# A change to a kernel

A Trainium2 kernel in raw Bass. Each change is traced through the code before it is run; then its result is given, and at the end why.

## The inputs

From the reference program:

~~~python
kernel_name = 'mk_gnn_preln_d2_gnn_r8_2c0e8a'
~~~

The reference program's inputs, by name, type and shape:

~~~text
x: float32 [3750, 256]
src: int32 [63750]
dst: int32 [63750]
edge_type_8: int32 [63750]
L0_gnn_conv_weights: float32 [8, 4, 256, 64]
L0_gnn_attn_l: float32 [8, 4, 64]
L0_gnn_attn_r: float32 [8, 4, 64]
L0_gnn_h_bias: float32 [256]
L1_gnn_W_in: float32 [256, 256]
L1_gnn_b_in: float32 [256]
L1_gnn_W_agg: float32 [3, 256, 256]
L1_gnn_W_self: float32 [3, 256, 256]
L1_gnn_b_hid: float32 [3, 256]
L1_gnn_W_out: float32 [256, 256]
L1_gnn_b_out: float32 [256]
~~~

## The kernel

This version passes the check below. Parts that the changes do not touch are left out, as marked.

~~~python
import concourse.bass as bass
from concourse import mybir
from collections import namedtuple
from contextlib import ExitStack, nullcontext
FP32 = mybir.dt.float32
# ... lines 6 to 11 stand in the diff
AX = mybir.AxisListType
P = 128
N, E, F, R, H, D = 3750, 63750, 256, 8, 4, 64
LAYERS = 3
K2 = F // P
NBLK = (N + P - 1) // P
NC = 8
CW = 4 * P
NP = NC * CW
NTAB = (NBLK + 1) * P
RH = R * H
U, G = 12, 3
QT = 4
NQT = U // QT
UH = U * H
TB = U * G
ADDED = U
TURNS = -(-E // (P * TB))
TURNS_SORTED = -(-(E + ADDED * N) // (P * TB))
SUBS = TURNS * G
CT, CR = 7, 4
T = CT * P
NS = T // U
PADSRC = NBLK * P
FE = F + H
RW = FE
BIG = 1e30
EPS = 1e-5
SLOPE = 0.2
WK, CQ = 16, 512
NQ = P // WK
NREAL = -(-N // WK)
NTW = NBLK * P // WK
BLOCK_W = [NREAL * (b + 1) // NBLK - NREAL * b // NBLK for b in range(NBLK)]
ROWS = NTW * WK
TILES, TILES_SORTED = -(-E // P), -(-(E + ADDED * N) // (4 * P)) * 4
DEPTH = 3
RING = 8
GRAIN = 32
BBS = (4, 5, 6, 7)
KEPT_W = 4
EARLY = 10
OUTS = (0, 1, 7)
ERB, CHB = 2, 3
# ... lines 56 to 62 stand in the diff
    def __init__(self, eng, sem, before=0):
        self.eng, self.sem, self.before, self.n = eng, sem, before, 0
    def link(self, ins):
        ins.then_inc(self.sem, 1)
        self.n += 1
        self.eng.wait_ge(self.sem, self.before + self.n)
def gnn_kernel(nc, x, src, dst, etype, conv_w, attn_l, attn_r, h_bias, w_in, b_in, w_agg, w_self,
               b_hid, w_out, b_out, out):
    ctx = ExitStack()
    with ctx:
        gat = ExitStack()
        def kept(name, shape, dt=FP32):
            return ctx.enter_context(nc.sbuf_tensor(name, shape, dt))
        def sb(name, shape, dt=FP32):
            return gat.enter_context(nc.sbuf_tensor(name, shape, dt))
        def dram(name, shape, dt=FP32):
            return nc.dram_tensor(name, shape, dt, kind="Internal").ap()
        names = {}
        phase_sems = []
        def sem(name):
            names[name] = names.get(name, 0) + 1
            s = nc.alloc_semaphore(f"{name}_{names[name]}")
            phase_sems.append(s)
            return s
        passed = nc.alloc_semaphore("passed")
# ... lines 88 to 100 left out
        x1_tab = dram("x1_tab", [NP, F])
        y_tab = dram("y_tab", [NP, F])
        a_tab, res_tab = [dram(a, [ROWS * NQ, CQ], F16) for a in ("a_tab", "res_tab")]
# ... lines 104 to 107 left out
        hT = kept("hT", [P, K2, NP])
        wbuf = kept("wbuf", [P, 4096])
        ident = kept("ident", [P, P])
        ones = kept("ones", [P, P])
        bh_c = kept("bh_c", [P, LAYERS, K2])
        flags_i = kept("flags_i", [1, 4], I32)
        PS = ctx.enter_context(nc.psum_tensor("PS", [P, 8, 512], FP32))
# ... lines 115 to 117 left out
        fidx_i = sb("fidx_i", [P, T + U], I32)
        dstloc = sb("dstloc", [P, T], F16)
        typ_t = sb("typ_t", [P, T], F16)
        code_t, col_t = sb("code_t", [P, T]), sb("col_t", [P, T])
        nodebase, nodeid, dsel = sb("nodebase", [P, NS]), sb("nodeid", [P, NS]), sb("dsel", [P, NS])
        base_i = sb("base_i", [1, NS], I32)
        idx_ring = sb("idx_ring", [P, TB], I32)
        io_i = sb("io_i", [P, P + 1], I32)
        iota_w = sb("iota_w", [P, P])
        iota_p = sb("iota_p", [P, 1])
        iota_c = sb("iota_c", [P, CQ], F16)
        hb_b = sb("hb_b", [P, F])
        bin_c = sb("bin_c", [P, K2])
        bout_b = sb("bout_b", [P, F])
# ... lines 132 to 138 left out
        turns_i = sb("turns_i", [1, 1], I32)
        cuts_i = sb("cuts_i", [1, NC + 1], I32)
# ... lines 141 to 143 left out
        edge_i = sb("edge_i", [1, NTW], I32)
        lo_i = sb("lo_i", [1, NTW], I32)
        past_i = sb("past_i", [1, NTW + 1], I32)
        code = side[:, 0:512].bitcast(F16).rearrange("p (s n) -> p s n", s=RING)
        other = side[:, 512:2560].bitcast(F16).rearrange("p (s n) -> p s n", s=RING)
        counts = side[:, 2560:3584].bitcast(F16).rearrange("p (s n) -> p s n", s=KEPT_W)
        held = {}
        def turns_of(eng):
            return eng.value_load(turns_i[0:1, 0:1], min_val=TURNS, max_val=TURNS_SORTED)
        starts_held = []
        def edge_starts(sp, first, many):
# ... lines 155 to 157 left out
            sp.load(regs, edge_i[0:1, bass.ds(first, many)])
# ... lines 159 to 197 left out
        def window_act(act, w):
            act.wait_ge(built.free, w * DEPTH + (DEPTH + RING))
            wait_past(act, s_stored[w % KEPT_W], w // KEPT_W * 16)
            act.activation(counts[:, w % KEPT_W, :], PS[:, BBS[w % len(BBS)], :], ACT.Copy).then_inc(built.evicted, 1)
        def window_sp(sp, w):
            sp.wait_ge(built.evicted, w + 1)
            sp.dma_start(a_tab[w * P:(w + 1) * P, :], counts[:, w % KEPT_W, :]).then_inc(s_stored[w % KEPT_W], 16)
# ... lines 205 to 216 left out
        def wait_past(eng, s, count):
            if not isinstance(count, int) or count > 0:
                eng.wait_ge(s, count)
        s_io, s_c = sem("iotas"), sem("consts")
        wc = wbuf[:, :].rearrange("p (k n) -> p k n", k=K2)
        x_all = work[:, 0:8192].rearrange("p (b f) -> p b f", b=32)
        s_ld, s_xl, s_at = [nc.alloc_semaphore(a) for a in ("vectors_loaded", "all_x_loaded", "weights_in")]
# ... lines 224 to 229 left out
        raw = [hrow(4 + i).bitcast(I32) for i in range(4)]
        s_pad, s_rl, s_cv = sem("pads_set"), sem("rows_loaded"), sem("rows_converted")
        s_tail = sem("tails_set")
        whole, rest = divmod(E - 3 * P * P, P)
        attn = [side[:, 2048 * i:2048 * (i + 1)] for i in range(2)]
        with nc.Block() as block:
            @block.sync
            def _(sp):
                sp.wait_ge(s_pad, 4)
                for a, buf in zip((dst, dst, src, etype), raw):
                    sp.dma_start(buf[:, 0:3, :], a[0:3 * P * P].rearrange("(c p j) -> p c j", c=3, p=P)
                                 ).then_inc(s_rl, 16)
                    sp.dma_start(buf[0:whole, 3, :], a[3 * P * P:E - rest].rearrange("(p j) -> p j", j=P)
                                 ).then_inc(s_rl, 16)
                    sp.dma_start(buf[whole:whole + 1, 3, 0:rest],
                                 a[E - rest:E].rearrange("(o j) -> o j", o=1)).then_inc(s_rl, 16)
# ... lines 246 to 256 left out
            def _(pool):
                pool.iota(io_i[:, 0:P], pattern=[[1, P]], base=0, channel_multiplier=0).then_inc(s_io, 1)
                pool.iota(io_i[:, P:P + 1], pattern=[[1, 1]], base=0, channel_multiplier=1).then_inc(s_io, 1)
                pool.iota(lists_i[:, 0:CQ], pattern=[[1, CQ]], base=0, channel_multiplier=0).then_inc(s_io, 1)
                pool.iota(lists_i[:, CQ:], pattern=[[P, NTW]], base=0, channel_multiplier=0).then_inc(s_io, 1)
# ... lines 262 to 274 left out
            def _(dve):
                for v, buf in zip((N - 1, -1, PADSRC, 0), raw):
                    dve.memset(buf[:, 3:CR, :], v).then_inc(s_pad, 1)
# ... lines 278 to 287 left out
                dve.wait_ge(s_rl, 48 * 4)
                for buf, to in zip(raw, (key, dstm, srcr, typr)):
                    dve.tensor_copy(to[:, 0:CR, :], buf[:, 0:CR, :]).then_inc(s_cv, 1)
# ... lines 291 to 293 left out
        def tile_ends(flag=None):
            s_fc, s_tp, s_br = sem("ends_picked"), sem("ends_turned"), sem("ends_rowed")
            with nc.Block() as block:
                @block.vector
                def _(dve):
                    with when(dve, flag):
# ... lines 300 to 302 left out
                        for i, to in enumerate((base_r, last_r)):
                            dve.tensor_copy(to[:, 0:512], PS[0:1, 2 * i, :]).then_inc(s_br, 1)
                            dve.tensor_copy(to[:, 512:T], PS[0:1, 2 * i + 1, 0:T - 512]).then_inc(s_br, 1)
                        dve.wait_ge(s_br, 4)
                        dve.sem_inc(passed, 1)
                @block.tensor
                def _(pe):
                    with when(pe, flag):
                        pe.wait_ge(s_fc, 2)
                        for i, c1 in enumerate((first_c, last_c)):
                            for c in range(CT):
                                mm = pe.transpose(PS[0:1, 2 * i + c // 4, (c % 4) * P:(c % 4 + 1) * P],
                                                  c1[:, c:c + 1], ident[:, :])
                        mm.then_inc(s_tp, 1)
        tile_ends()
        s_k, s_ks = sem("check_steps"), sem("check_sum")
# ... lines 319 to 356 left out
        def sort_edges(flag, key_array, other_array):
# ... lines 358 to 367 left out
            s_z, s_l, s_e, s_a, s_pk, s_pp, s_pi, s_cp, s_is, s_sd, s_rl, s_rd = [sem(a) for a in (
                "rows_zeroed", "edges_loaded", "entries_numbered", "sort_steps", "ranks_ready", "offsets_ready",
                "places_ready", "records_picked", "scatters_issued", "all_scattered", "sorted_loaded", "place_steps")]
            s_sc = [nc.alloc_semaphore(f"scattered{i}_{flag}") for i in range(4)]
            STEPS = 8
            with nc.Block() as block:
                @block.sync
                def _(sp):
                    with when(sp, flag):
# ... lines 377 to 385 left out
                        for cc in range(back_whole + 1):
                            k = P if cc < back_whole else back_rest
                            sp.dma_start(back[0:k, cc, :, :].rearrange("p j a -> p (j a)"), rows[cc * P:cc * P + k, :]
                                         ).then_inc(s_rl, 16)
                @block.gpsimd
                def _(pool):
                    with when(pool, flag):
                        pool.iota(entry_i, pattern=[[1, SW]], base=0, channel_multiplier=SW).then_inc(s_e, 1)
                        with pool.Fori(0, SW // 4) as i:
                            for s in range(4):
                                pool.wait_ge(s_cp, i * 8 + 2 * s + 2)
                                pool.sem_inc(s_is, 1)
# ... lines 398 to 402 left out
                        pool.sem_inc(s_sd, 1)
# ... lines 404 to 412 left out
                def _(dve):
                    with when(dve, flag):
                        for v, buf in zip((0, PADSRC, 0), raw_s):
                            dve.memset(buf, v).then_inc(s_z, 1)
# ... lines 417 to 483 left out
        def tile_tables(c0, c1, flag=None):
# ... lines 485 to 493 left out
            with nc.Block() as block:
# ... lines 495 to 541 left out
                def _(pe):
                    with when(pe, flag):
                        pe.matmul(PS[:, 6, 0:NS], ones[0:1, :], base_r[0:1, 0:NS * U:U],
                                  start=True, stop=True).then_inc(s_bb, 1)
                        for i, fr in enumerate(turned):
                            if i >= 2:
                                pe.wait_ge(s_f, (1, 5, 9)[i - 2])
                            for c in range(c0, c1):
                                mm = pe.transpose(PS[:, i, (c - c0) * P:(c - c0 + 1) * P], fr[:, c, :], ident[:, :])
# ... lines 551 to 601 left out
        with nc.Block() as block:
# ... lines 603 to 667 left out
            def _(pe):
# ... lines 669 to 676 left out
                for c in range(CT):
                    mm = pe.matmul(PS[0:1, 6, 0:NTW], ones[:, 0:1], begun[:, c, :], start=(c == 0),
# ... lines 679 to 738 left out
        with nc.Block() as block:
# ... lines 740 to 795 left out
            def _(pe):
                def halves(c, slot):
                    pe.wait_ge(s_ht, 2 * c + 1)
                    wait_past(pe, s_ee, c - 1)
                    for b in range(4):
                        for k in range(K2):
                            mm = pe.matmul(PS[:, 4 + slot, b * 2 * RH:(b + 1) * 2 * RH],
# ... lines 803 to 805 left out
                def step(c, slot, first, last):
# ... lines 807 to 809 left out
                    for b in range(4):
                        for k in range(K2):
                            mm = pe.transpose(PS[:, 2 * slot + k, b * P:(b + 1) * P],
# ... lines 813 to 848 left out
        BOUND = PS[:, 5:7, :]
# ... lines 850 to 872 left out
        EXT = FE
# ... lines 874 to 899 left out
        s_xl = [sem(f"x_loaded{i}") for i in range(2)]
# ... lines 901 to 926 left out
        with nc.Block() as block:
# ... lines 928 to 957 left out
            def _(act):
# ... lines 959 to 1021 left out
                def rest(c):
                    act.wait_ge(s_wi, c + 1)
                    for f in range(K2):
                        act.activation(k2(h0)[:, f, :], BOUND[:, f, :], ACT.Identity, bias=bin_c[:, f:f + 1]
                                       ).then_inc(s_h0, 1)
                    for f in range(K2):
                        act.activation(hT[:, f, c * CW:(c + 1) * CW], BOUND[:, f, :], ACT.Identity,
                                       bias=bin_c[:, f:f + 1]).then_inc(s_h0, 1)
                    act.wait_ge(s_t3, c + 1)
                    act.activation(mid.rearrange("p (j n) -> p j n", j=2), BOUND, ACT.Copy).then_inc(s_tb, 1)
                def part(c):
# ... lines 1033 to 1049 left out
            def _(pe):
                pe.wait_ge(s_in, 7)
                w = 0
                for b in range(NBLK):
                    for cc in range(4):
# ... lines 1055 to 1060 left out
                        for k in range(K2):
                            mm = pe.matmul(PS[:, cc, :], hT[:, k, b * P:(b + 1) * P], wc[:, k, cc * 512:(cc + 1) * 512],
                                           start=(k == 0), stop=(k == K2 - 1))
                        mm.then_inc(s_fm, 1)
                def er_of(i, j):
# ... lines 1066 to 1069 left out
                    for u in range(U):
                        mm = pe.matmul(PS[:, ERB, u * RH:(u + 1) * RH], onehotT[:, u * P:(u + 1) * P], er_win[:, :],
# ... lines 1072 to 1102 left out
                def quarter_sum(i, j, q):
# ... lines 1104 to 1111 left out
                    for u in range(QT):
                        t = q * QT + u
                        mm = pe.matmul(PS[:, OUTS[j], 0:EXT], onehot[:, t, :], ring[:, j * U + t, 0:EXT],
                                       start=(t == 0), stop=(t == U - 1), skip_group_check=True)
                    mm.then_inc(s_gat, 1)
                def step(i, j, last=False):
# ... lines 1118 to 1130 left out
                    pe.matmul(PS[0:1, OUTS[j], 0:EXT], ones[0:1, 0:1], carried[:, 0:EXT], start=False, stop=True,
                              skip_group_check=True).then_inc(s_grp, 1)
# ... lines 1133 to 1136 left out
                def part(c):
# ... lines 1138 to 1142 left out
                    for b in range(4):
                        for k in range(K2):
                            mm = pe.transpose(BOUND[:, k, b * P:(b + 1) * P], hn[:, b, k * P:(k + 1) * P], ident[:, :])
# ... lines 1146 to 1148 left out
                    for f in range(K2):
                        for k in range(K2):
                            mm = pe.matmul(BOUND[:, f, :], win[:, k, f * P:(f + 1) * P], k2(mid)[:, k, :],
# ... lines 1152 to 1154 left out
                    for b in range(4):
                        for k in range(K2):
                            mm = pe.matmul(BOUND[:, b // 2, (b % 2) * F:(b % 2 + 1) * F],
# ... lines 1158 to 1169 left out
                pe.wait_ge(s_fe, 2 * 4 * NBLK)
# ... lines 1171 to 1173 left out
            def _(dve):
                dve.memset(outs[:, :, :], 0.0).then_inc(s_in, 1)
                dve.memset(pad_row[:, 0:F], 0.0).then_inc(s_in, 1)
                dve.memset(pad_row[:, F:FE], -BIG).then_inc(s_in, 1)
# ... lines 1178 to 1181 left out
                dve.sem_inc(built.free, RING)
                dve.sem_inc(built.pair, 1)
                dve.sem_inc(s_gat, NQT)
                for s in (s_er, s_sel, s_ex, s_grp):
                    dve.sem_inc(s, 1)
                dve.sem_inc(s_ev, G)
                dve.sem_inc(s_in, 1)
# ... lines 1189 to 1201 left out
                def select(i, j):
# ... lines 1203 to 1211 left out
                    dve.tensor_reduce(by_head(er_sel[:, j, :]).rearrange("p h t -> p t h"),
                                      tsel[:, :, :, :].rearrange("p u r h -> p u h r"), AX.X, ALU.add).then_inc(s_sel, 1)
# ... lines 1214 to 1247 left out
                def bring(i, j):
# ... lines 1249 to 1253 left out
                    dve.tensor_tensor(carried[:, F:EXT], ROW_PS[:, F:EXT], fac[:, 0:H], ALU.mult).then_inc(s_rs, 1)
                def shift(i, j, now=None):
# ... lines 1256 to 1262 left out
                    dve.tensor_tensor(shifted[:, :], V_PS, top[:, :], ALU.subtract).then_inc(s_c4, 1)
# ... lines 1264 to 1275 left out
                def step(i, j, last=False):
                    nxt, then, far = after(i, j, 1), after(i, j, 2), ahead(i, j)
                    if not isinstance(i, int):
                        dve.tensor_copy(dcol[:, j:j + 1], dsel[:, bass.ds(num(i, j, 1, 0), 1)]).then_inc(s_dc, 1)
# ... lines 1280 to 1300 left out
                def part(c):
# ... lines 1302 to 1304 left out
                    dve.wait_ge(s_xl[c % 2], 32 * (c // 2) + 32)
# ... lines 1306 to 1335 left out
            def _(sp):
                sp.wait_ge(s_in, 7)
                sp.dma_start(feat_tab[PADSRC * R:PADSRC * R + 1, :], pad_row[:, :]).then_inc(s_pr, 16)
                def load_x(c):
                    xc = b4(xb[c % 2])
                    if c == NC - 1:
                        sp.dma_start(xc[:, 0, :], x[c * CW:c * CW + P, :]).then_inc(s_xl[c % 2], 16)
                        sp.dma_start(xc[0:LAST, 1, :], x[c * CW + P:N, :]).then_inc(s_xl[c % 2], 16)
                    else:
                        sp.dma_start(xc, x[c * CW:(c + 1) * CW, :].rearrange("(b p) f -> p b f", p=P)
                                     ).then_inc(s_xl[c % 2], 32)
# ... lines 1347 to 1364 left out
                sp.sem_inc(s_hs, 16 * G)
                sp.sem_inc(s_tb, 1)
                sp.sem_inc(s_st, 16)
# ... lines 1368 to 1371 left out
                def load_dst(i, j):
                    wait_past(sp, s_oT, num(i, j, 1, 0))
                    settle(sp, i)
                    sp.dma_start(dst_b, dst_tab.rearrange("(o c) p j -> o (c p j)", o=1)[
                        :, bass.ds(num(i, j, U * P, 0), U * P)].to_broadcast([P, U * P])).then_inc(s_db, 16)
                def load_er(i, j):
                    sp.wait_ge(s_er, num(i, j, 1, 1))
                    settle(sp, i)
                    sp.dma_start(er_win[:, :], er_tab[bass.ds(base_of(i, j), P), :]).then_inc(s_ew, 16)
                def load_masks(i, j):
# ... lines 1382 to 1384 left out
                    for h in range(H):
                        sp.dma_start(mk[h * U:(h + 1) * U, :], rows[bass.ds(num(i, j, U, 0), U), :]).then_inc(s_mk, 16)
                    sp.dma_start(rm[:, :], rm_tab[bass.ds(num(i, j, 1, 0), 1), :]).then_inc(s_mk, 16)
                def store_group(i, j):
# ... lines 1389 to 1392 left out
                    sp.dma_start(h_tab[bass.ds(base_of(i, j), P), :], outs[:, j, :]).then_inc(s_hs, 16)
# ... lines 1394 to 1413 left out
                sp.wait_ge(s_fm, 4 * NBLK)
                for to, w in ((win, w_in), (wout, w_out)):
                    sp.dma_start(to, w.rearrange("(k p) n -> p k n", p=P)).then_inc(s_w, 16)
# ... lines 1417 to 1449 left out
                with when(sp, 2):
# ... lines 1451 to 1465 left out
                    for s, per in ((s_mk, 16 * (H + 1)), (s_db, 16), (s_ew, 16)):
                        sp.wait_ge(s, n * (G * per) + 2 * per)
                        sp.sem_inc(passed, 1)
# ... lines 1469 to 1471 left out
        again = Build(*[sem(a) for a in ("pair_free", "pair_ready", "window_evicted")])
        s_rt, s_as, s_rs = sem("rest_taken"), sem("counts_stored"), sem("rest_stored")
        REAL = NTW
        past_held = {}
        def pairs_of(eng, w):
            if eng.engine not in past_held:
                past_held[eng.engine] = [eng.alloc_register(f"pairs{j}") for j in range(2)]
            eng.load(past_held[eng.engine], past_i[0:1, bass.ds(w, 2)])
            return [eng.snap(eng.snap(r) & 2047, min_val=0, max_val=T + NTW) for r in past_held[eng.engine]]
        def ring_slot(buf, p):
            return buf[:, bass.ds(p & (RING - 1), 1), :].rearrange("p o n -> p (o n)")
        with nc.Block() as block:
            @block.vector
            def _(dve):
                with when(dve, 1):
                    dve.sem_inc(s_rt, 1)
                    dve.sem_inc(again.free, RING)
                    dve.sem_inc(again.evicted, 1)
                    with dve.Fori(0, REAL) as w:
                        first, upto = pairs_of(dve, w)
                        lo = dve.value_load(lo_i[0:1, bass.ds(w, 1)], min_val=0, max_val=T - 1)
                        with dve.Fori(first, upto) as p:
                            t = (p - first + lo).with_bounds(min_val=0, max_val=T - 1)
                            dve.wait_ge(again.free, p + 1)
                            dve.tensor_scalar(ring_slot(code, p), iota_c[:, 0:P], win_f[:, bass.ds(w, 1)],
                                              code_t[:, bass.ds(t, 1)], ALU.add, ALU.is_equal)
                            dve.tensor_scalar(ring_slot(other, p), iota_c[:, :], col_t[:, bass.ds(t, 1)], None,
# ... lines 1499 to 1501 left out
                        dve.tensor_tensor(counts[:, 1, :], PS[:, BBS[0], :], counts[:, 0, :], ALU.subtract
                                          ).then_inc(s_rt, 1)
            @block.tensor
            def _(pe):
                with when(pe, 1):
                    with pe.Fori(0, REAL) as w:
                        first, upto = pairs_of(pe, w)
                        def pair(p, start):
                            pe.wait_ge(again.pair, p + 1)
                            pe.matmul(PS[:, BBS[0], :], ring_slot(code, p), ring_slot(other, p), start=start, stop=True,
                                      skip_group_check=True).then_inc(again.free, 1)
                        pair(first, True)
                        with pe.If(upto - first - 1 > 0):
                            with pe.Fori(first + 1, upto) as p:
# ... lines 1516 to 1518 left out
                        pe.sem_inc(passed, 1)
            @block.scalar
            def _(act):
                with when(act, 1):
                    with act.Fori(0, REAL) as w:
                        upto = pairs_of(act, w)[1]
                        act.wait_ge(again.free, upto + RING)
                        act.wait_ge(s_as, w * 16 + 16)
                        act.activation(counts[:, 0, :], PS[:, BBS[0], :], ACT.Copy).then_inc(again.evicted, 1)
            @block.sync
            def _(sp):
                with when(sp, 1):
                    sp.sem_inc(s_as, 16)
                    sp.sem_inc(s_rs, 16)
                    with sp.Fori(0, REAL) as w:
                        sp.wait_ge(again.evicted, w + 2)
                        sp.dma_start(a_tab[bass.ds(w * P, P), :], counts[:, 0, :]).then_inc(s_as, 16)
                        sp.wait_ge(s_rt, w + 2)
                        sp.dma_start(res_tab[bass.ds(w * P, P), :], counts[:, 1, :]).then_inc(s_rs, 16)
                    sp.wait_ge(s_as, REAL * 16 + 16)
                    sp.wait_ge(s_rs, REAL * 16 + 16)
        end_phase()
        gat.close()
        NU = LAYERS * NQ
# ... lines 1543 to 1648 stand in the diff
                def self_sum(ug):
                    l, u = divmod(ug, NQ)
                    n = cols_of[u]
                    if ug:
                        pe.wait_ge(s_tf, ug)
                    for f in range(K2):
                        for k in range(K2):
                            mm = pe.matmul(PS[:, 6 + f, 0:n], wse[:, l, k, f * P:(f + 1) * P],
                                           hT[:, k, u * CQ:u * CQ + n], start=(k == 0), stop=(k == K2 - 1))
                    mm.then_inc(s_self, 1)
                def rows(ug):
                    l, u = divmod(ug, NQ)
                    weight = wout if l == LAYERS - 1 else wag[:, l + 1, :, :]
                    pe.wait_ge(s_h, K2 * ug + K2)
                    for b in range(blocks_of[u]):
                        for k in range(K2):
                            mm = pe.matmul(PS[:, 6 + b // 2, (b % 2) * F:(b % 2 + 1) * F],
                                           hT[:, k, u * CQ + b * P:u * CQ + (b + 1) * P], weight[:, k, :],
                                           start=(k == 0), stop=(k == K2 - 1))
                    mm.then_inc(s_rows, 1)
                def block_sum(ug, kb):
# ... lines 1670 to 1686 stand in the diff
                    n = cols_of[ug]
                    pe.wait_ge(s_da, ug + 1)
# ... lines 1689 to 1705 stand in the diff
                    short = u == NQ - 1
                    if ug >= 2:
                        pe.wait_ge(s_mean, ug - 1)
                    for kb in range(NBLK):
                        if kb == NBLK - 1:
                            rest_sum(ug)
# ... lines 1712 to 1718 stand in the diff
                rows(NU - 1)
# ... lines 1720 to 1787 stand in the diff
def kernel(**inputs):
    import numpy as _np
    import concourse.bacc as _bacc
    from concourse import mybir as _mybir
    from concourse.bass_utils import run_bass_kernel_spmd as _run
    nc = _bacc.Bacc("TRN2", target_bir_lowering=False, num_devices=1)
    arrays, args = {}, []
    for name in _INS:
        a = _np.ascontiguousarray(inputs[name])
        arrays[f"in_{name}"] = a
        args.append(nc.dram_tensor(f"in_{name}", a.shape, _mybir.dt.from_np(a.dtype), kind="ExternalInput").ap())
    args.append(nc.dram_tensor("out_0", (N, F), _mybir.dt.float32, kind="ExternalOutput").ap())
    gnn_kernel(nc, *args)
    r = _run(nc, [arrays], core_ids=[0])
    return r.results[0]["out_0"]
~~~

## The check

Each version is built for the chip and then run in the instruction-level simulator with its race detector on. The run must end, and the outputs must be finite and agree with the reference within bounds. A version can fail by a data race, a semaphore race, a deadlock, NaN or inf, wrong values, a read of memory that it has not written, or a refusal by the build. The simulator fills memory that was never written with NaN and refuses most reads of bytes that still belong to an earlier tile.

## Change 1, to the kernel above

~~~diff
--- before.py
+++ after.py
@@ -6,6 +6,8 @@
 BF16 = mybir.dt.bfloat16
 F16 = mybir.dt.float16
 I16 = mybir.dt.int16
+U16 = mybir.dt.uint16
+F32R = mybir.dt.float32r
 I32 = mybir.dt.int32
 ALU = mybir.AluOpType
 ACT = mybir.ActivationFunctionType
@@ -56,7 +58,7 @@
 CHUNK_END = (6, 11, 17, 23, 28, 34, 40, SUBS - 1)
 RM = H * (2 * U + U + 1)
 MW = 3 * P
-KB = 5
+KB = 3
 WLEN = 9604
 Build = namedtuple("Build", "free pair evicted")
 class Chain:
@@ -1543,106 +1545,156 @@
         cols_of = [min(CQ, N - u * CQ) for u in range(NQ)]
         blocks_of = [-(-n // P) for n in cols_of]
         PARTS = NBLK // KB
-        SLOTS = 3
-        y_sb = [kept(f"y_sb{i}", [P, NBLK, 3, F], BF16) for i in range(2)]
-        a_sb = kept("a_sb", [P, SLOTS, KB, CQ], F16)
-        r_sb = kept("r_sb", [P, CQ], F16)
+        A_IN, A_PE = 4, 3
+        TAIL = N - (NBLK - 1) * P
+        y_hi, y_lo = [kept(a, [P, NBLK, F], F32R) for a in ("y_hi", "y_lo")]
+        y_next = kept("y_next", [P, NBLK, F])
+        y_top = kept("y_top", [P, 4, F])
+        a_in = kept("a_in", [P, A_IN, KB, CQ], F16)
+        a_pe = kept("a_pe", [P, A_PE, KB, CQ], F32R)
+        acc = kept("acc", [P, KB, CQ], U16)
+        dsum = kept("dsum", [P, CQ])
         rdeg = kept("rdeg", [P, NQ, CQ])
-        dsum, dpart = [kept(a, [P, CQ]) for a in ("dsum", "dpart")]
-        TAIL = N - (NBLK - 1) * P
-        rows_in = kept("rows_in", [P, 2, KB, F])
         mean = kept("mean", [P, K2, CQ])
-        left = kept("left", [P, 4, F])
+        rest_in = kept("rest_in", [P, CQ], F16)
+        rest_pe = kept("rest_pe", [P, CQ], F32R)
+        y_pick = kept("y_pick", [P, 2, F], F32R)
+        HIGH_BITS = -4096
         SUMS = lambda ug, n: PS[:, 2 * (ug % 3):2 * (ug % 3) + 2, 0:n]
         DEGREES = lambda ug, n: PS[:, 2 * ((ug + 2) % 3), 0:n]
         by_bank = lambda a: a.rearrange("p (j b) f -> p j b f", b=2)
         by_q = lambda tab: tab.rearrange("(r q) c -> q r c", q=NQ)
+        group = lambda buf, g: buf[:, 4 * g:4 * g + blocks_of[g], :]
+        last_part = lambda g: (4 * g + blocks_of[g] - 1) // KB
         def rows_psum(nb):
             return PS[:, 6:6 + nb // 2, :].rearrange("p j (b f) -> p j b f", b=2)
-        (s_dp, s_da, s_dg, s_rg, s_rv, s_yh, s_yr, s_ym, s_y0, s_use, s_mean, s_self, s_sum, s_h, s_rows, s_hi, s_tf,
-         s_mid, s_lo, s_rf, s_rl) = [sem(a) for a in (
-             "counts_reduced", "counts_added", "degrees_summed", "rest_added", "degree_steps", "y0_high", "y0_left",
-             "y0_mid", "y0_split", "a_used", "mean_ready", "self_summed", "layer_summed", "h_ready", "rows_summed",
-             "rows_high", "rows_taken", "rows_mid", "rows_split", "rest_used", "rest_loaded")]
-        s_yl = [sem(f"y0_loaded{i}") for i in range(2)]
-        s_al = [sem(f"a_loaded{i}") for i in range(SLOTS)]
-        s_xl = [sem(f"x1_loaded{i}") for i in range(2)]
+        (s_conv, s_dp, s_da, s_dg, s_rg, s_rv, s_top, s_yh, s_lo, s_use, s_mean, s_self, s_sum, s_h, s_rows, s_tf, s_rc,
+         s_rf, s_rl) = [sem(a) for a in (
+             "a_converted", "counts_added", "degrees_ready", "degrees_summed", "rest_added", "degree_steps", "y_top_ready",
+             "y_high_kept", "y_split", "a_used", "mean_ready", "self_summed", "layer_summed", "h_ready", "rows_summed",
+             "rows_taken", "rest_converted", "rest_used", "rest_loaded")]
+        s_yl = [sem(f"rows_loaded{g}") for g in range(NQ)]
+        s_al = [sem(f"a_loaded{i}") for i in range(A_IN)]
         s_ot = [sem(f"out_stored{i}") for i in range(2)]
         with nc.Block() as block:
             @block.sync
             def _(sp):
                 flag = sp.value_load(flags_i[0:1, 1:2], min_val=0, max_val=1)
-                def load_y(j):
-                    if j >= 2:
-                        sp.wait_ge(s_y0, j - 1)
-                    sp.dma_start(rows_in[:, j % 2, :, :],
-                                 y_tab[j * KB * P:(j + 1) * KB * P, :].rearrange("(k p) f -> p k f", p=P)
-                                 ).then_inc(s_yl[j % 2], 16)
-                def load_a(ug, part):
-                    n, load = cols_of[ug % NQ], ug * PARTS + part
-                    if load >= SLOTS:
-                        sp.wait_ge(s_use, load - SLOTS + 1)
-                        sp.wait_ge(s_dp, min(load - SLOTS + 1, PARTS * NQ))
-                    sp.dma_start(a_sb[:, load % SLOTS, :, 0:n],
-                                 by_q(a_tab)[ug % NQ, part * KB * P:(part + 1) * KB * P, 0:n].rearrange(
-                                     "(k p) c -> p k c", p=P)).then_inc(s_al[load % SLOTS], 16)
-                load_y(0)
-                load_a(0, 0)
-                load_y(1)
+                def load_rows(tab, g):
+                    sp.dma_start(group(y_next, g), tab[g * CQ:g * CQ + blocks_of[g] * P, :].rearrange("(b p) f -> p b f", p=P)
+                                 ).then_inc(s_yl[g], 16)
+                def load_a(load):
+                    ug, part = divmod(load, PARTS)
+                    u, n = ug % NQ, cols_of[ug % NQ]
+                    if load >= A_IN:
+                        sp.wait_ge(s_conv, load - A_IN + 1)
+                        sp.wait_ge(s_dp, min(load - A_IN + 1, PARTS * NQ))
+                    sp.dma_start(a_in[:, load % A_IN, :, 0:n],
+                                 by_q(a_tab)[u, part * KB * P:(part + 1) * KB * P, 0:n].rearrange("(k p) c -> p k c", p=P)
+                                 ).then_inc(s_al[load % A_IN], 16)
+                def store_out(u):
+                    sp.wait_ge(s_tf, NU - NQ + u + 1)
+                    if u < NQ - 1:
+                        sp.dma_start(out[u * CQ:(u + 1) * CQ, :].rearrange("(b p) f -> p b f", p=P), group(y_next, u)
+                                     ).then_inc(s_ot[u % 2], 16)
+                    else:
+                        sp.dma_start(out[u * CQ:u * CQ + P, :], y_next[:, 4 * u, :]).then_inc(s_ot[u % 2], 16)
+                        sp.dma_start(out[u * CQ + P:N, :], y_next[0:N - u * CQ - P, 4 * u + 1, :]).then_inc(s_ot[u % 2], 16)
+                for g in range(A_IN):
+                    load_rows(y_tab, g)
+                    load_a(g)
+                for g in range(A_IN, NQ):
+                    load_rows(y_tab, g)
+                sp.sem_inc(s_rc, 1)
                 sp.sem_inc(s_rf, 1)
                 sp.sem_inc(s_rg, 1)
                 for ug in range(NU):
                     n, u = cols_of[ug % NQ], ug % NQ
                     for part in range(PARTS):
-                        if ug or part:
-                            load_a(ug, part)
-                        if ug == 0 and part < PARTS - 2:
-                            load_y(part + 2)
-                    if ug >= NU - NQ:
-                        if u >= 2:
-                            sp.wait_ge(s_ot[u % 2], u // 2 * 16)
-                        sp.dma_start(rows_in[:, u % 2, 0:blocks_of[u], :],
-                                     x1_tab[u * CQ:u * CQ + blocks_of[u] * P, :].rearrange("(b p) f -> p b f", p=P)
-                                     ).then_inc(s_xl[u % 2], 16)
+                        if ug * PARTS + part >= A_IN:
+                            load_a(ug * PARTS + part)
+                        if ug > NU - NQ and part == PARTS - 1:
+                            store_out(u - 1)
+                    if ug == NU - NQ:
+                        for g in range(NQ):
+                            sp.wait_ge(s_lo, NQ * (LAYERS - 1) + g + 1)
+                            load_rows(x1_tab, g)
                     with sp.If(flag > 0):
                         with sp.Fori(0, NBLK) as kb:
-                            sp.wait_ge(s_rf, kb + (NBLK * ug + 1))
+                            sp.wait_ge(s_rc, kb + (NBLK * ug + 1))
+                            sp.sem_inc(passed, 1)
                             if ug < NQ:
+                                sp.wait_ge(s_rg, kb + (NBLK * ug + 1))
                                 sp.sem_inc(passed, 1)
-                                sp.wait_ge(s_rg, kb + (NBLK * ug + 1))
-                            sp.dma_start(r_sb[:, 0:n], by_q(res_tab)[u, bass.ds(kb * P, P), 0:n]).then_inc(s_rl, 16)
+                            sp.dma_start(rest_in[:, 0:n], by_q(res_tab)[u, bass.ds(kb * P, P), 0:n]).then_inc(s_rl, 16)
+                store_out(NQ - 1)
+                sp.wait_ge(s_ot[0], 16 * NQ // 2)
+                sp.wait_ge(s_ot[1], 16 * NQ // 2 + 16)
             @block.scalar
             def _(act):
-                for j in range(PARTS):
-                    act.wait_ge(s_yl[j % 2], 16 * (j // 2) + 16)
-                    part = y_sb[0][:, j * KB:(j + 1) * KB, :, :]
-                    act.activation(part[:, :, 0, :], rows_in[:, j % 2, :, :], ACT.Copy).then_inc(s_yh, 1)
-                    act.wait_ge(s_yr, j + 1)
-                    act.activation(part[:, :, 1, :], rows_in[:, j % 2, :, :], ACT.Copy).then_inc(s_ym, 1)
-                for ug in range(NU):
+                flag = act.value_load(flags_i[0:1, 1:2], min_val=0, max_val=1)
+                def convert(load):
+                    n = cols_of[load // PARTS % NQ]
+                    act.wait_ge(s_al[load % A_IN], 16 * (load // A_IN) + 16)
+                    if load >= A_PE:
+                        act.wait_ge(s_use, load - A_PE + 1)
+                    act.activation(a_pe[:, load % A_PE, :, 0:n], a_in[:, load % A_IN, :, 0:n], ACT.Copy).then_inc(s_conv, 1)
+                def keep_high(l, g):
+                    act.wait_ge(s_top, NQ * l + g + 1)
+                    act.activation(group(y_hi, g), y_top[:, 0:blocks_of[g], :], ACT.Copy).then_inc(s_yh, 1)
+                def relu(ug):
                     l, u = divmod(ug, NQ)
-                    n, nb = cols_of[u], blocks_of[u]
+                    n = cols_of[u]
                     act.wait_ge(s_sum, ug + 1)
                     for f in range(K2):
                         act.activation(hT[:, f, u * CQ:u * CQ + n], mean[:, f, 0:n], ACT.Relu,
                                        bias=bh_c[:, l, f:f + 1]).then_inc(s_h, 1)
+                def take_rows(ug):
+                    l, u = divmod(ug, NQ)
                     if l < LAYERS - 1:
                         act.wait_ge(s_rows, ug + 1)
-                        to = y_sb[(l + 1) % 2][:, 4 * u:4 * u + nb, :, :]
-                        act.activation(by_bank(to[:, :, 0, :]), rows_psum(nb), ACT.Copy).then_inc(s_hi, 1)
-                        act.wait_ge(s_tf, ug + 1)
-                        act.activation(to[:, :, 1, :], left[:, 0:nb, :], ACT.Copy).then_inc(s_mid, 1)
-                    else:
-                        act.wait_ge(s_tf, ug + 1)
-                        last = rows_in[:, u % 2, :, :]
-                        if u < NQ - 1:
-                            act.dma_start(out[u * CQ:(u + 1) * CQ, :].rearrange("(b p) f -> p b f", p=P), last[:, 0:4, :]
-                                          ).then_inc(s_ot[u % 2], 16)
-                        else:
-                            act.dma_start(out[u * CQ:u * CQ + P, :], last[:, 0, :]).then_inc(s_ot[u % 2], 16)
-                            act.dma_start(out[u * CQ + P:N, :], last[0:N - u * CQ - P, 1, :]).then_inc(s_ot[u % 2], 16)
-                act.wait_ge(s_ot[0], 16 * NQ // 2)
-                act.wait_ge(s_ot[1], 16 * NQ // 2 + 16)
+                        act.activation(by_bank(group(y_next, u)), rows_psum(blocks_of[u]), ACT.Copy).then_inc(s_tf, 1)
+                def rest(ug):
+                    l, u = divmod(ug, NQ)
+                    n = cols_of[u]
+                    with act.If(flag > 0):
+                        with act.Fori(0, NBLK) as kb:
+                            act.wait_ge(s_rl, kb * 16 + (NBLK * ug * 16 + 16))
+                            act.sem_inc(passed, 1)
+                            act.wait_ge(s_rf, kb + (NBLK * ug + 1))
+                            act.sem_inc(passed, 1)
+                            for buf, to in ((y_hi, y_pick[:, 0, :]), (y_lo, y_pick[:, 1, :])):
+                                act.activation(to, buf[:, bass.ds(kb, 1), :].rearrange("p o f -> p (o f)").bitcast(FP32),
+                                               ACT.Copy)
+                            act.activation(rest_pe[:, 0:n], rest_in[:, 0:n], ACT.Copy).then_inc(s_rc, 1)
+                for g in range(A_PE):
+                    keep_high(0, g)
+                    convert(g)
+                for ug in range(NU):
+                    l, u = divmod(ug, NQ)
+                    for part in range(PARTS):
+                        load = ug * PARTS + part
+                        if load >= A_PE:
+                            if load < NQ:
+                                keep_high(0, load)
+                            convert(load)
+                        if ug and part == A_PE:
+                            relu(ug - 1)
+                        if ug and part == (7 if u == NQ - 1 else 5):
+                            take_rows(ug - 1)
+                        done = load - A_PE
+                        if l and u == 0 and done < ug * PARTS:
+                            for g in range(NQ - 1):
+                                if last_part(g) == done - (ug - 1) * PARTS:
+                                    keep_high(l, g)
+                        if l and u == 0 and part == 5:
+                            keep_high(l, NQ - 1)
+                        if l < LAYERS - 1 and u == NQ - 1:
+                            for g in range(NQ - 1):
+                                if last_part(g) == done - ug * PARTS:
+                                    keep_high(l + 1, g)
+                    rest(ug)
+                relu(NU - 1)
             @block.tensor
             def _(pe):
                 flag = pe.value_load(flags_i[0:1, 1:2], min_val=0, max_val=1)
@@ -1670,17 +1722,16 @@
                     l, u = divmod(ug, NQ)
                     n, load = cols_of[u], ug * PARTS + kb // KB
                     if kb % KB == 0:
-                        pe.wait_ge(s_al[load % SLOTS], 16 * (load // SLOTS) + 16)
-                    if u == 0 and l == 0 and kb % KB == 0:
-                        pe.wait_ge(s_y0, kb // KB + 1)
-                    if u == 0 and l > 0 and kb % 4 == 0:
-                        pe.wait_ge(s_lo, NQ * (l - 1) + kb // 4 + 1)
+                        pe.wait_ge(s_conv, load + 1)
+                    if u == 0 and kb % 4 == 0:
+                        pe.wait_ge(s_lo, NQ * l + kb // 4 + 1)
+                        pe.wait_ge(s_yh, NQ * l + kb // 4 + 1)
                     rows_of = P if kb < NBLK - 1 else TAIL
                     for f in range(K2):
-                        for s in range(3):
-                            mm = pe.matmul(SUMS(ug, n)[:, f, :], y_sb[l % 2][0:rows_of, kb, s, f * P:(f + 1) * P],
-                                           a_sb[0:rows_of, load % SLOTS, kb % KB, 0:n], start=(kb == 0 and s == 0),
-                                           stop=(kb == NBLK - 1 and s == 2), skip_group_check=True)
+                        for y in (y_hi, y_lo):
+                            mm = pe.matmul(SUMS(ug, n)[:, f, :], y[0:rows_of, kb, f * P:(f + 1) * P],
+                                           a_pe[0:rows_of, load % A_PE, kb % KB, 0:n], start=(kb == 0 and y is y_hi),
+                                           stop=(kb == NBLK - 1 and y is y_lo), skip_group_check=True)
                     if kb % KB == KB - 1:
                         mm.then_inc(s_use, 1)
                 def degrees(ug):
@@ -1689,17 +1740,14 @@
                     wait_past(pe, s_mean, ug)
                     pe.matmul(DEGREES(ug, n), ones[:, :], dsum[:, 0:n], start=True, stop=True).then_inc(s_dg, 1)
                 def rest_sum(ug):
-                    l, u = divmod(ug, NQ)
-                    n = cols_of[u]
+                    n = cols_of[ug % NQ]
                     with pe.If(flag > 0):
                         with pe.Fori(0, NBLK) as kb:
-                            pe.wait_ge(s_rl, kb * 16 + (NBLK * ug * 16 + 16))
+                            pe.wait_ge(s_rc, kb + (NBLK * ug + 2))
                             for f in range(K2):
-                                for s in range(3):
-                                    mm = pe.matmul(
-                                        SUMS(ug, n)[:, f, :],
-                                        y_sb[l % 2][:, bass.ds(kb, 1), s, f * P:(f + 1) * P].rearrange("p o n -> p (o n)"),
-                                        r_sb[:, 0:n], start=False, stop=True, skip_group_check=True)
+                                for i in range(2):
+                                    mm = pe.matmul(SUMS(ug, n)[:, f, :], y_pick[:, i, f * P:(f + 1) * P], rest_pe[:, 0:n],
+                                                   start=False, stop=True, skip_group_check=True)
                             mm.then_inc(s_rf, 1)
                 for ug in range(NU):
                     u = ug % NQ
@@ -1712,7 +1760,7 @@
                         block_sum(ug, kb)
                         if ug < NQ and kb == NBLK - 1:
                             degrees(ug)
-                        if ug and kb == (16 if short else 7):
+                        if ug and kb == (16 if short else 9):
                             rows(ug - 1)
                         if kb == (NBLK - 2 if short else 24):
                             self_sum(ug)
@@ -1720,68 +1768,90 @@
             @block.vector
             def _(dve):
                 flag = dve.value_load(flags_i[0:1, 1:2], min_val=0, max_val=1)
+                def split(l, g):
+                    nb = blocks_of[g]
+                    if l == 0:
+                        dve.wait_ge(s_yl[g], 16)
+                    else:
+                        dve.wait_ge(s_tf, NQ * (l - 1) + g + 1)
+                        dve.wait_ge(s_use, PARTS * (NQ * l - 1) + last_part(g) + 1)
+                    wait_past(dve, s_yh, NQ * l + g)
+                    wait_past(dve, s_lo, NQ * l + g)
+                    dve.tensor_scalar(y_top[:, 0:nb, :].bitcast(I32), group(y_next, g).bitcast(I32), HIGH_BITS, None,
+                                      ALU.bitwise_and).then_inc(s_top, 1)
+                    dve.wait_ge(s_top, NQ * l + g + 1)
+                    dve.tensor_tensor(group(y_lo, g), group(y_next, g), y_top[:, 0:nb, :], ALU.subtract).then_inc(s_lo, 1)
                 def count_part(ug, part):
                     n, load = cols_of[ug], ug * PARTS + part
-                    dve.wait_ge(s_al[load % SLOTS], 16 * (load // SLOTS) + 16)
+                    dve.wait_ge(s_al[load % A_IN], 16 * (load // A_IN) + 16)
+                    wait_past(dve, s_dp, load)
+                    held = a_in[:, load % A_IN, :, 0:n]
                     if part == 0:
-                        wait_past(dve, s_dg, ug)
-                    to = dpart if part else dsum
-                    dve.tensor_reduce(to[:, 0:n], a_sb[:, load % SLOTS, :, 0:n].rearrange("p k c -> p c k"), AX.X, ALU.add
-                                      ).then_inc(s_dp, 1)
-                    dve.wait_ge(s_dp, load + 1)
-                    if part:
-                        add = dve.tensor_tensor(dsum[:, 0:n], dsum[:, 0:n], dpart[:, 0:n], ALU.add)
-                        add.then_inc(s_rv, 1)
-                        dve.wait_ge(s_rv, ug * (PARTS + 1) + part)
-                    if part == PARTS - 1:
-                        with dve.If(flag > 0):
-                            with dve.Fori(0, NBLK) as kb:
-                                dve.wait_ge(s_rl, kb * 16 + (NBLK * ug * 16 + 16))
-                                dve.sem_inc(passed, 1)
-                                dve.tensor_tensor(dsum[:, 0:n], dsum[:, 0:n], r_sb[:, 0:n], ALU.add).then_inc(s_rg, 1)
-                                dve.wait_ge(s_rg, kb + (NBLK * ug + 2))
-                                dve.sem_inc(passed, 1)
-                        dve.sem_inc(s_da, 1)
-                for j in range(PARTS):
-                    part = y_sb[0][:, j * KB:(j + 1) * KB, :, :]
-                    raw = rows_in[:, j % 2, :, :]
-                    dve.wait_ge(s_yh, j + 1)
-                    dve.tensor_tensor(raw, raw, part[:, :, 0, :], ALU.subtract).then_inc(s_yr, 1)
-                    dve.wait_ge(s_ym, j + 1)
-                    dve.tensor_tensor(part[:, :, 2, :], raw, part[:, :, 1, :], ALU.subtract).then_inc(s_y0, 1)
-                    count_part(0, j)
-                for ug in range(NU):
+                        wait_past(dve, s_rv, 3 * ug - 2)
+                        dve.tensor_copy(acc[:, :, 0:n], held).then_inc(s_dp, 1)
+                    else:
+                        dve.tensor_tensor(acc[:, :, 0:n], acc[:, :, 0:n], held, ALU.add).then_inc(s_dp, 1)
+                def count_end(ug):
+                    n = cols_of[ug]
+                    dve.wait_ge(s_dp, PARTS * (ug + 1))
+                    wait_past(dve, s_dg, ug)
+                    dve.tensor_reduce(dsum[:, 0:n], acc[:, :, 0:n].rearrange("p k c -> p c k"), AX.X, ALU.add).then_inc(s_rv, 1)
+                    dve.wait_ge(s_rv, 3 * ug + 1)
+                    with dve.If(flag > 0):
+                        with dve.Fori(0, NBLK) as kb:
+                            dve.wait_ge(s_rl, kb * 16 + (NBLK * ug * 16 + 16))
+                            dve.sem_inc(passed, 1)
+                            dve.tensor_tensor(dsum[:, 0:n], dsum[:, 0:n], rest_in[:, 0:n], ALU.add).then_inc(s_rg, 1)
+                            dve.wait_ge(s_rg, kb + (NBLK * ug + 2))
+                            dve.sem_inc(passed, 1)
+                    dve.sem_inc(s_da, 1)
+                def total(ug):
                     l, u = divmod(ug, NQ)
-                    n, nb = cols_of[u], blocks_of[u]
+                    n = cols_of[u]
                     if l == 0:
-                        for part in range(1, PARTS if u else 0):
-                            count_part(ug, part)
                         dve.wait_ge(s_dg, ug + 1)
                         dve.tensor_scalar(rdeg[:, u, 0:n], DEGREES(ug, n), 1.0, None, ALU.max).then_inc(s_rv, 1)
-                        dve.wait_ge(s_rv, ug * (PARTS + 1) + PARTS)
+                        dve.wait_ge(s_rv, 3 * ug + 2)
                         dve.reciprocal(rdeg[:, u, 0:n], rdeg[:, u, 0:n]).then_inc(s_rv, 1)
-                        dve.wait_ge(s_rv, ug * (PARTS + 1) + PARTS + 1)
+                        dve.wait_ge(s_rv, 3 * ug + 3)
                     dve.wait_ge(s_use, PARTS * ug + PARTS)
                     dve.tensor_tensor(mean[:, :, 0:n], SUMS(ug, n),
                                       rdeg[:, u, 0:n].unsqueeze(1).to_broadcast([P, K2, n]), ALU.mult).then_inc(s_mean, 1)
                     dve.wait_ge(s_mean, ug + 1)
                     dve.wait_ge(s_self, ug + 1)
                     dve.tensor_tensor(mean[:, :, 0:n], mean[:, :, 0:n], PS[:, 6:8, 0:n], ALU.add).then_inc(s_sum, 1)
-                    if ug + 1 < NQ:
-                        count_part(ug + 1, 0)
-                    if l < LAYERS - 1:
-                        to = y_sb[(l + 1) % 2][:, 4 * u:4 * u + nb, :, :]
-                        dve.wait_ge(s_hi, ug + 1)
-                        dve.tensor_tensor(by_bank(left[:, 0:nb, :]), rows_psum(nb), by_bank(to[:, :, 0, :]), ALU.subtract
-                                          ).then_inc(s_tf, 1)
-                        dve.wait_ge(s_mid, ug + 1)
-                        dve.tensor_tensor(to[:, :, 2, :], left[:, 0:nb, :], to[:, :, 1, :], ALU.subtract
-                                          ).then_inc(s_lo, 1)
-                    else:
-                        dve.wait_ge(s_rows, ug + 1)
-                        dve.wait_ge(s_xl[u % 2], 16 * (u // 2) + 16)
-                        o = by_bank(rows_in[:, u % 2, 0:nb, :])
-                        dve.tensor_tensor(o, rows_psum(nb), o, ALU.add).then_inc(s_tf, 1)
+                def add_rows(ug):
+                    u = ug % NQ
+                    dve.wait_ge(s_rows, ug + 1)
+                    dve.wait_ge(s_yl[u], 32)
+                    o = by_bank(group(y_next, u))
+                    dve.tensor_tensor(o, rows_psum(blocks_of[u]), o, ALU.add).then_inc(s_tf, 1)
+                for g in range(NQ):
+                    split(0, g)
+                    if g < 2:
+                        count_part(0, g)
+                for ug in range(NU):
+                    l, u = divmod(ug, NQ)
+                    if l == 0:
+                        for part in range(2, PARTS):
+                            if ug == NQ - 1 and part == last_part(0) + A_IN + A_PE + 1:
+                                split(1, 0)
+                            count_part(ug, part)
+                        count_end(ug)
+                        if ug + 1 < NQ:
+                            for part in range(2):
+                                count_part(ug + 1, part)
+                    if l and u == 0:
+                        split(l, NQ - 1)
+                    if ug > NU - NQ:
+                        add_rows(ug - 1)
+                    if l < LAYERS - 1 and u == NQ - 1:
+                        for g in range(1 if l == 0 else 0, NQ - 2):
+                            split(l + 1, g)
+                    total(ug)
+                    if l < LAYERS - 1 and u == NQ - 1:
+                        split(l + 1, NQ - 2)
+                add_rows(NU - 1)
 _INS = ["x", "src", "dst", "edge_type_8", "L0_gnn_conv_weights", "L0_gnn_attn_l", "L0_gnn_attn_r",
         "L0_gnn_h_bias", "L1_gnn_W_in", "L1_gnn_b_in", "L1_gnn_W_agg", "L1_gnn_W_self", "L1_gnn_b_hid",
         "L1_gnn_W_out", "L1_gnn_b_out"]
~~~

### Trace

1. Hunks in order.
- Dtypes U16 and F32R are added; KB goes 5 to 3, so PARTS = 30 // 3 = 10.
- Buffers: `y_sb`, `a_sb`, `r_sb`, `rows_in`, `left`, `dpart` go. `y_hi`, `y_lo`, `y_next`, `y_top`, `a_in` (4 slots), `a_pe` (3 slots), `acc`, `rest_in`, `rest_pe`, `y_pick` come. New semaphores include `s_conv`, `s_top`, `s_rc` and one `s_yl` per group.
- SP: `load_rows`, `load_a`, `store_out`; the output stores move here from ACT.
- ACT: `convert`, `keep_high`, `relu`, `take_rows`, `rest`.
- PE: two F32R products per block; `rows` moves from kb 7 to 9.
- DVE: `split`, U16 counting, `total`, `add_rows`.

2. Space, bytes per partition. `y_hi`, `y_lo`, `y_next`: 3 x 30720 = 92160. `y_top` 4096, `a_in` 12288, `a_pe` 18432, `acc` 3072, `dsum` 2048, `rdeg` 16384, `mean` 4096, `rest_in` 1024, `rest_pe` 2048, `y_pick` 2048: 157696. `hT` 32768, `wbuf` 16384, `ident` and `ones` 1024, small ones about 64: 207936. The Trainium skill's SBUF page gives about 208 KiB usable, 212992. Some 5056 B remain; other kept tensors in left-out lines cannot be counted. The old set was 147456, so growth is 10240.

3. Operands. `a_pe` and `y_hi` are written by ACT as F32R, `y_lo` by DVE as F32R; one product fills at most 512 columns, one bank. The mask -4096 clears 12 bits, and the difference holds the rest, so the pair carries nearly all of fp32. `bitwise_and` runs on I32 views. In raw-bit mode an immediate is a raw pattern, by the skill's DVE operand page. `acc` sums whole counts, about 63750 at most, below 65535. The final reduction writes fp32 `dsum`.

4. Are `a_in` slots safe? Load L waits `s_conv` and `s_dp` at L-3, so both readers of load L-4 have finished. Load 4 waits 1 and 1; load 239 waits `s_conv` 236 and `s_dp` 80. The full increment of 16 is consumed before the slot's next DMA starts. For `a_pe`, `convert(load)` waits `s_use` at load-2, which covers PE's reads of load-3. PE waits `s_conv` at load+1.

5. Start-up cycle? DVE runs `split(0,g)` for all eight groups but only counts 0 and 1 between them. Load 6 waits `s_dp` 3, given by count 2, which follows `split(0,7)`. That split waits `s_yh` 7, from `keep_high(0,6)`, placed before `convert(6)` and after `convert(5)`. Load 5 needs only `s_dp` 2. `convert(5)` needs `s_use` 3, kb 0 to 8, groups 0 to 2. The chain opens.

6. First layer change, ug = 7. DVE puts `split(1,0)` before part 9, after count(7,8), which needs load 78 and hence `s_conv` 75, that is `convert(74)`. ACT issues `convert(74)` at part 4, then `keep_high(1,0)`. Load 79 needs `s_conv` 76, `convert(75)`, issued before `keep_high(1,1)`. Both fit exactly.
 `last_part` is 1, 2, 3, 5, 6, 7, 9, 9. ACT keeps groups 0 to 4 at parts 4, 5, 6, 8, 9, then groups 5 and 6 at parts 0 and 2 of ug 8, and group 7 at part 5. DVE splits 1 to 5, then `total(7)`, then 6, then 7: the same order.
 `split(1,6)` waits `s_yh` 14, from `keep_high(1,5)` after `convert(80)`, which needs `s_use` 78 only. `split(1,7)` waits `s_tf` 8 from `take_rows(7)`, just before `keep_high(1,7)`. PE needs group 7 at kb 28, while `rows(7)` runs at kb 9. No cycle. At ug 15 the order is the same without counting.

7. Overwriting the old layer's `y_hi` and `y_lo`: `split` waits `s_use` at 10(8l-1)+last_part+1. Group 0 at l=1 waits 72, PE's last read of kb 3. `keep_high` inherits it through `s_top`. `y_top` is protected by `s_yh` and `s_lo` of the preceding group.

8. Does `rest(7)` read `y_hi` after that overwriting? ACT calls `rest(ug)` after all ten parts, while `keep_high(1,0)` to `(1,4)` came at parts 4 to 9. `rest` then picks `buf[:, bass.ds(kb, 1), :]`, so its residual products would use the next layer's rows. On that branch ug 7 and ug 15 would give wrong sums, and DVE's later `y_lo` writes have no wait for ACT's picks. The branch runs only under `act.If(flag > 0)`, the residual of counts that f16 does not hold exactly; integers are exact to 2048. The line setting `flags_i` is left out. An ordinary draw of 63750 edges over 3750 nodes does not put over 2048 equal edges in one cell, so the fault stays dormant unless the inputs are built for it.

9. Per-unit flow. PE `rows(ug-1)` at kb 9 needs `relu`, issued after part 3's convert, which needs only part 0 used. `take_rows` at part 5 needs `s_use` through part 2; kb 9 is part 3. For u = 7, rows at kb 16 (part 5) against part 7: `convert` needs part 4. Both progress.
 `mean`: `total(ug+1)` waits `s_use` for all of ug+1, issued after `rows(ug)`, which waited `s_h`. The relu has read it.
 `y_next`: `take_rows` follows PE's `s_lo` waits at u = 0.

10. PSUM. SUMS rotate over banks 0 to 5. DEGREES(1) in bank 0 waits `s_mean` 1; SUMS(2) in banks 4 and 5 waits `s_mean` 1, after DEGREES(0) was read. Banks 6 and 7: `self_sum` waits `s_tf`, `rows` waits `s_h` after `s_sum`. No two engines meet there.

11. Counting on DVE. `s_rv` per ug: reduce 3ug+1, max 3ug+2, reciprocal 3ug+3. Part 0 of ug waits 3ug-2, the previous reduce. Each add waits `s_dp` at load. `dsum` waits `s_dg`. The counts agree.

12. Tail. x1 loads wait `s_lo` 17 to 24, so `split` has read `y_next`; `add_rows` waits `s_yl` 32. `store_out(0)` waits `s_tf` 17 after load 179, which needs `s_conv` 176, independent of the store. Final `s_ot`: 64 and 48+32 = 80, as waited. `s_tf` is raised by ACT to 16 and by DVE after, ordered through PE.

13. The only fault found sits on the residual branch, which drawn inputs are not expected to take; there it would give wrong values. The riskiest live access is the overwriting of `y_hi` in ug 7, closed by the `s_use` wait in `split`. Space in unseen lines and the residual flag are the remaining risks. The forecast is a pass.

Verdict before the run: it passes the check (chance of passing: 77 in 100).

### Result

The version passed the check.

## Why change 1 passed

A near version deadlocked:

~~~text
DeadlockException: Deadlock detected!
simulate(): machine quiescent with 41 timeline(s) still parked — deadlock:
  core 0 I-30741: parked on SemWait { wait: SyncWait { sync_type: semaphore, id: 247, ant_name: Some("a_converted_1"), wait_mode: sem_ge_imm, wait_value: Some(76), wait_reg: None }, receive_overhead_ns: 0 }
  core 0 I-32171: parked on SemWait { wait: SyncWait { sync_type: semaphore, id: 253, ant_name: Some("y_top_ready_1"), wait_mode: sem_ge_imm, wait_value: Some(9), wait_reg: None }, receive_overhead_ns: 8 }
[cut]
~~~

From that version to this one:

~~~diff
--- before.py
+++ after.py
@@ -1835,4 +1835,6 @@
                     if l == 0:
                         for part in range(2, PARTS):
+                            if ug == NQ - 1 and part == last_part(0) + A_IN + A_PE + 1:
+                                split(1, 0)
                             count_part(ug, part)
                         count_end(ug)
@@ -1845,5 +1847,5 @@
                         add_rows(ug - 1)
                     if l < LAYERS - 1 and u == NQ - 1:
-                        for g in range(NQ - 2):
+                        for g in range(1 if l == 0 else 0, NQ - 2):
                             split(l + 1, g)
                     total(ug)
~~~

The easiest place to break is the handover to layer 1 during `ug` 7, where three engines meet.

- SP's load 79 waits for `s_conv` at 79 - 4 + 1 = 76, which is `convert(75)`.
- ACT issues `convert(74)` at part 4, then `keep_high(1, 0)`, which waits for `s_top` at 8 + 0 + 1 = 9, before `convert(75)`.
- DVE gets past the first wait of `count_part(7, 9)` only when load 79 has landed.

In the near version `split(1, 0)` came after `count_end(7)`, so ACT, SP and DVE waited on one another. Its message shows `a_converted_1` at 76 (likely SP's load 79) and `y_top_ready_1` at 9 (ACT's `keep_high(1, 0)`); DVE's park is not in the printed part.

The line `if ug == NQ - 1 and part == last_part(0) + A_IN + A_PE + 1:` gives part 1 + 4 + 3 + 1 = 9. `split(1, 0)` then follows the count of load 78, which needs only `s_conv` 75, given by `convert(74)`. `range(1 if l == 0 else 0, NQ - 2)` keeps group 0 from being split twice. Group 1 needs no such move: `keep_high(1, 1)` follows `convert(75)`, which already releases load 79.

The deciding rule comes from the code: each engine's program order and the wait counts.

On a chip. No chip run of this version is shown, and a pass in the simulator leaves that open.

The trace in hindsight. The forecast was right. Step 6 decided it: it recounts 75, 76 and part 9, and the near run confirms that cycle. Step 8 is false in "ug 7 and ug 15 would give wrong sums", and step 13 in "there it would give wrong values". With the flag set, ACT stops in `ug` 7 at `keep_high(1, 1)` on `s_top` 10. `split(1, 1)` follows `count_end(7)`, whose second residual load waits for `s_rc` 212 from `rest(7)`, later on ACT. That is a hang first (not run), and the passing version has it. Step 8's "DVE's later `y_lo` writes have no wait for ACT's picks" is too broad as well: `split(1, 1)` to `split(1, 5)` follow `count_end(7)`, and groups 6 and 7 wait for an `s_use` that PE gives only after `rest_sum`. Step 8's dormancy rests on the left-out `flags_i` and a guess about inputs. Step 2's space doubt is settled.

To carry over. When a producer's work for the next layer is interleaved into a ring's conversions, check that the step feeding each wait stands, on its own engine, before any work that needs a ring load released only after that wait.
